# A change to a kernel

A Trainium2 kernel in Tile for eight cores. Each change is traced through the code before it is run; then its result is given, and at the end why.

## The inputs

From the reference program:

~~~python
kernel_name = 'mk_rec_standalone_d1_rec_r8_47feda'
_drawn_inputs = setup_float32
def setup_float32(seed: int=0):
    np.random.seed(seed)
    _w = jnp.asarray
    def _rec_inputs():
        import jax
        import jax.numpy as jnp
        _rk = jax.random.key(0)
        r_x = jax.random.bernoulli(jax.random.fold_in(_rk, 1), 0.0003262, (512, 12288)).astype(jnp.float32)
        return r_x
    r_x = _rec_inputs()
    def _L0_rec_setup():
        import jax, jax.numpy as jnp
        import numpy as np
        B = 256
        IN_DIM = 12288
        H1 = 256
        H2 = 32
        key = jax.random.key(0)
        ks = jax.random.split(key, 7)
        x = (jax.random.uniform(ks[0], (B, IN_DIM), dtype=jnp.float32) < 32.0 / IN_DIM).astype(jnp.float32)
        s1 = 1.0 / np.sqrt(IN_DIM)
        s2 = 1.0 / np.sqrt(H1)
        s3 = 1.0 / np.sqrt(H2)
        return {'x': x, 'W1': jax.random.normal(ks[1], (H1, IN_DIM), dtype=jnp.float32) * s1, 'b1': jax.random.normal(ks[2], (H1,), dtype=jnp.float32) * s1, 'W2': jax.random.normal(ks[3], (H2, H1), dtype=jnp.float32) * s2, 'b2': jax.random.normal(ks[4], (H2,), dtype=jnp.float32) * s2, 'Wout': jax.random.normal(ks[5], (1, H2), dtype=jnp.float32) * s3, 'bout': jax.random.normal(ks[6], (1,), dtype=jnp.float32) * s3}
    _L0_rec_all = _L0_rec_setup()
    _L0_rec_in = {k: v for k, v in _L0_rec_all.items() if k in ('W1', 'b1', 'W2', 'b2', 'Wout', 'bout')}
    del _L0_rec_all
    return {'r_x': r_x, 'L0_rec_W1': _L0_rec_in['W1'], 'L0_rec_b1': _L0_rec_in['b1'], 'L0_rec_W2': _L0_rec_in['W2'], 'L0_rec_b2': _L0_rec_in['b2'], 'L0_rec_Wout': _L0_rec_in['Wout'], 'L0_rec_bout': _L0_rec_in['bout']}
def setup_float32(seed=0):
    import zlib
    import numpy as np
    out = dict(_drawn_inputs(seed))
    spreads = {}
    factors = {'L0_rec_b1': 4.287}
    for name, (base, spread) in spreads.items():
        noise = np.random.default_rng([zlib.crc32(name.encode()), seed]).standard_normal(out[name].shape)
        drawn = base * np.exp(spread * noise) if base else spread * noise
        out[name] = jnp.asarray(drawn.astype(out[name].dtype))
    for name, factor in factors.items():
        out[name] = (out[name] * factor).astype(out[name].dtype)
    return out
def setup_inputs():
    return {k: jnp.asarray(v).astype(jnp.bfloat16) for k, v in setup_float32(0).items()}
~~~

## The kernel

This version passes the check below.

~~~python
from concourse import mybir
import concourse.bass as bass
BF = mybir.dt.bfloat16
F32 = mybir.dt.float32
ALU = mybir.AluOpType
ACT = mybir.ActivationFunctionType
AXL = ("core_a", "core_b", "hbm")
G = [list(range(8))]
UNITS = [64] * 5 + [96, 48, 48]
NX = 8
NM = 5
NR = 6
BR = sum(UNITS[:NR])
CR = BR // 8
N_WARM = 6
def input_shard_spec():
    return {"r_x": (None, AXL), "L0_rec_W1": (None, AXL)}
def kernel(tc, ins, outs):
    nc = tc.nc
    x, w1 = ins["r_x"], ins["L0_rec_W1"]
    b1, w2, b2 = ins["L0_rec_b1"], ins["L0_rec_W2"], ins["L0_rec_b2"]
    wo, bo = ins["L0_rec_Wout"], ins["L0_rec_bout"]
    out = outs[0]
    KS = x.shape[1]
    KG = KS // 4
    NC = KG // 64
    H2 = w2.shape[0]
    S, P = nc.sync, nc.gpsimd
    with tc.sbuf_pool(name="sb", bufs=1) as sb, tc.psum_pool(name="tp", bufs=3) as tp, \
            tc.psum_pool(name="mp", bufs=1) as mp, tc.psum_pool(name="ap", bufs=3) as ap, tc.manual_schedule():
        wn = sb.tile([128, 2, KG], BF, name="wn")
        wb = sb.tile([128, KS], BF, name="wb")
        wc = sb.tile([128, KS], BF, name="wc")
        xn = [sb.tile([128, 2, KG], BF, name=f"xn{i}") for i in range(NX)]
        recv = [sb.tile([128, 8, CR], BF, name=f"recv{h}") for h in range(2)]
        send = sb.tile([128, 2, BR], BF, name="send")
        recv2 = [[sb.tile([128, 8, n], BF, name=f"recv2_{u}_{h}") for h in range(2)] for u, n in enumerate(UNITS[NR:])]
        send2 = [[sb.tile([128, n], BF, name=f"send2_{u}_{h}") for h in range(2)] for u, n in enumerate(UNITS[NR:])]
        ya = sb.tile([CR, 8], BF, name="ya")
        ys = [sb.tile([128, 1], BF, name=f"ys{i}") for i in range(2)]
        w2s = sb.tile([128, 256], BF, name="w2s")
        b1b = sb.tile([128, 2], BF, name="b1b")
        b1f = sb.tile([128, 2], F32, name="b1f")
        b1c = sb.tile([128, 64], BF, name="b1c")
        rows = sb.tile([128, 2, H2 + 1], BF, name="rows")
        sel = sb.tile([128, 128], BF, name="sel")
        zer = sb.tile([128, 512], BF, name="zer")
        warm = sb.tile([1, 1], F32, name="warm")
        ident = sb.tile([128, 128], BF, name="ident")
        wt = [sb.tile([128, NC, 4, 32], F32, name=f"wt{i}") for i in range(2)]
        xt = [sb.tile([128, NC, 2 if i < NM else 2 * (NX - NM), 32], F32, name=f"xt{i}") for i in range(NM + 1)]
        w2t = sb.tile([128, 2, H2 + 1], BF, name="w2t")
        wob = sb.tile([128, H2 + 1], F32, name="wob")
        h1 = [sb.tile([128, 2, 128], BF, name=f"h1_{i}") for i in range(2)]
        junk = [sb.tile([128, H2 + 1], F32, name=f"junk{i}") for i in range(2)]
        xr = x.rearrange("(q j) k -> j q k", j=32)
        w1r = w1[0:64, :].rearrange("(q j) k -> j q k", j=32)
        def blk(e, dst, src, q, qs):
            e.dma_start(out=dst[:, q, :], in_=src[:, qs, :].rearrange("j (g k) -> g j k", g=4))
        xjobs = [(xn[i], xr, q, 2 * i + q) for i in range(NX) for q in range(2)]
        S.dma_start(out=wb[:], in_=w1[128:256, :])
        blk(S, *xjobs[0])
        blk(P, *xjobs[1])
        S.dma_start(out=wc[0:64, :], in_=w1[64:128, :])
        nc.gpsimd.memset(ident[:], 1.0)
        nc.gpsimd.affine_select(out=ident[:], in_=ident[:], compare_op=ALU.is_equal,
                                fill=0.0, base=0, pattern=[[-1, 128]], channel_multiplier=1)
        nc.vector.memset(zer[:], 0.0)
        nc.vector.memset(w2s[:], 0.0)
        nc.vector.memset(wc[64:128, :], 0.0)
        t_hw, t_sw = 1.69, 1.79
        for n, job in enumerate([(wn, w1r, q, q) for q in range(2)] + xjobs[2:]):
            if n == 4:
                S.dma_start(out=w2s[0:H2, :], in_=w2[:, :])
                t_hw += 0.38
            if t_hw + 0.554 <= t_sw + 0.637:
                e, t_hw = S, t_hw + 0.554
            else:
                e, t_sw = P, t_sw + 0.637
            blk(e, *job)
        for t in (rows, sel, h1[0], h1[1]):
            nc.vector.memset(t[:], 0.0)
        nc.vector.memset(sel[0:1, :], 1.0)
        nc.vector.memset(rows[0:1, 0, H2:H2 + 1], 1.0)
        S.dma_start(out=b1b[:], in_=b1[:].rearrange("(h p) -> p h", p=128))
        S.dma_start(out=rows[0:1, 0, 0:H2], in_=b2[:].unsqueeze(0))
        P.dma_start(out=rows[0:1, 1, 0:H2], in_=wo[:, :])
        P.dma_start(out=rows[0:1, 1, H2:H2 + 1], in_=bo[:].unsqueeze(0))
        nc.scalar.copy(warm[:], zer[0:1, 0:1])
        dum = mp.tile([128, 512], F32, name="hs")
        for i in range(N_WARM):
            nc.tensor.matmul(dum[:], zer[:, 0:128], zer[:], start=True, stop=True)
        def transp(dst, src, q=0):
            s = src[:].bitcast(F32).rearrange("p q (i c) -> p q c i", i=32)
            for c in range(0, NC, 3):
                nc.vector.transpose(dst[:, c:c + 3, q:q + 2, :].rearrange("p c q j -> p q c j"), s[:, :, c:c + 3, :])
        def transp_rows(dst, src, q):
            s = src[:].bitcast(F32).rearrange("p q (i c) -> p q c i", i=32)
            for k in range(2):
                nc.vector.transpose(dst[:, :, q + k, :], s[:, k, :, :])
        def view(t):
            return t[:].rearrange("p c q j -> p c (q j)").bitcast(BF).rearrange("p c (r e) -> p c r e", e=2)
        shared = [ya[:]] + [r[:] for rs in [recv] + recv2 for r in rs]
        with tc.collective(replica_groups=G, shared_outs=shared, sems=3 + 2 * (len(UNITS) - NR)) as cc:
            w0v, w1v = view(wt[0]), view(wt[1])
            wbv = wb[:].rearrange("p (m c e) -> p c e m", e=2, c=NC)
            wcv = wc[:].rearrange("p (m c e) -> p c e m", e=2, c=NC)
            ps = []
            for c in range(NC):
                p = (tp, ap)[c % 2].tile([128, 2, 128], BF, name=("tps", "acc")[c % 2])
                for e in range(2):
                    nc.tensor.transpose(p[:, e, :], wbv[:, c, e, :], ident[:])
                ps.append(p)
            transp(xt[0], xn[0])
            for c in range(NC):
                (nc.vector.tensor_copy if c == 4 else nc.scalar.copy)(w1v[:, c, :, :].rearrange("p r e -> p e r"), ps[c][:])
            for c in range(0, NC, 2):
                p = (tp, ap)[c // 2 % 2].tile([128, 2, 2, 64], F32, name=("tps", "acc")[c // 2 % 2])
                for j in range(2):
                    for e in range(2):
                        nc.tensor.matmul(p[:, j, e, :], wcv[:, c + j, e, :], ident[:, 0:64], start=True, stop=True)
                nc.scalar.copy(w0v[:, c:c + 2, 64:128, :].rearrange("p c r e -> p c e r"), p[:])
            transp(wt[0], wn)
            def mm(xv, h, acc, cs=range(NC)):
                wv = view(wt[h])
                for c in cs:
                    for e in range(2):
                        nc.tensor.matmul(acc, wv[:, c, :, e], xv[:, c, :, e], start=(c + e == 0), stop=(c + e == NC))
            b = 0
            for u, n in enumerate(UNITS):
                i, o = min(u, NM), max(b - sum(UNITS[:NM]), 0)
                if u == NM:
                    for k in range(NM, NX):
                        (transp_rows if k > NM else transp)(xt[i], xn[k], 2 * (k - NM))
                elif u:
                    transp(xt[i], xn[u]) if u < NM else None
                if u == len(UNITS) - 1:
                    pw = tp.tile([128, H2 + 1], F32, name="tps")
                    nc.tensor.matmul(pw[:], sel[:], rows[:, 1, :], start=True, stop=True)
                xv = view(xt[i])[:, :, o:o + n, :]
                whole = ap.tile([128, 2, n], F32, name="acc") if u < NR - 1 else None
                for h in (1, 0):
                    acc = whole[:, h, :] if whole is not None else ap.tile([128, n], F32, name="acc")[:]
                    if u or h:
                        mm(xv, h, acc)
                    else:
                        mm(xv, h, acc, range(0, 4))
                        p2 = tp.tile([128, 2, 128], BF, name="tps")
                        for k in range(2):
                            nc.tensor.transpose(p2[:, k, :], w2s[:, 128 * k:128 * (k + 1)], ident[:])
                        mm(xv, h, acc, range(4, NC))
                    if u == NR - 1:
                        nc.scalar.copy(send[:, h, b:b + n], acc)
                    elif u >= NR:
                        v, sm = u - NR, cc.sems[3 + 2 * (u - NR) + h]
                        nc.scalar.copy(send2[v][h][:], acc)
                        inc = cc.remote_dma_broadcast_einops(recv2[v][h][:], send2[v][h][:], remote_sem=sm, repeat="R p c -> S p R c")
                        cc.wait_inc(sm, inc, acquire=[recv2[v][h][:]])
                if whole is not None:
                    nc.scalar.copy(send[:, :, b:b + n], whole[:])
                if u == 0:
                    nc.scalar.copy(w2t[:], p2[:, :, 0:H2 + 1])
                b += n
                if u == NR - 1:
                    for h in (1, 0):
                        inc = cc.remote_dma_broadcast_einops(recv[h][:], send[:, h, :].rearrange("p (s c) -> p s c", s=8),
                                                             remote_sem=cc.sems[h], rearrange="R p S c -> S p R c")
                        cc.wait_inc(cc.sems[h], inc, acquire=[recv[h][:]])
            nc.scalar.copy(wob[:], pw[:])
            nc.vector.tensor_copy(b1f[:], b1b[:])
            nc.vector.tensor_copy(b1c[:], b1b[:, 0:1].to_broadcast([128, 64]))
            def layer2_start(i):
                p3 = tp.tile([128, H2 + 1], F32, name="tps")
                nc.tensor.matmul(p3[:], sel[:], rows[:, 0, :], start=True, stop=False)
                nc.tensor.matmul(p3[:], h1[i][:, 1, :], w2t[:, 1, :], start=False, stop=False)
                return p3
            def layers23(i, p3):
                nc.tensor.matmul(p3[:], h1[i][:, 0, :], w2t[:, 0, :], start=False, stop=True)
                nc.vector.scalar_tensor_tensor(out=junk[i][:], in0=p3[:], scalar=0.0, in1=wob[:],
                                               op0=ALU.max, op1=ALU.mult, accum_out=ys[i][:])
            def sum_part(pool, name, parts, dst, h):
                n = dst.shape[1]
                hs = pool.tile([128, n], F32, name=name)
                if h == 0:
                    nc.tensor.matmul(hs[:], ident[:], b1c[:, 0:n], start=True, stop=False)
                for r, part in enumerate(parts):
                    nc.tensor.matmul(hs[:], ident[:], part, start=(h == 1 and r == 0), stop=(r == 7))
                if h:
                    nc.scalar.activation(dst, hs[:], ACT.Relu, bias=b1f[:, h:h + 1])
                else:
                    nc.vector.tensor_scalar_max(dst, hs[:], 0.0)
            def sum_piece(v, h):
                o = sum(UNITS[NR:NR + v])
                sum_part(ap, "acc", [recv2[v][h][:, r, :] for r in range(8)], h1[1][:, h, o:o + UNITS[NR + v]], h)
            for h, pool, name in ((1, mp, "hs"), (0, mp, "hs2")):
                sum_part(pool, name, [recv[h][:, r, :] for r in range(8)], h1[0][:, h, 0:CR], h)
            sum_piece(0, 1)
            layers23(0, layer2_start(0))
            sum_piece(0, 0)
            inc = cc.remote_dma_broadcast_einops(ya[:].unsqueeze(2), ys[0][0:CR, :], remote_sem=cc.sems[2], repeat="R p f -> S p R f")
            sum_piece(1, 1)
            sum_piece(1, 0)
            layers23(1, layer2_start(1))
            cc.wait_inc(cc.sems[2], inc, acquire=[ya[:]])
        nc.sync.dma_start(out=out[0:BR, :].rearrange("(r p) o -> p (r o)", r=8), in_=ya[:])
        nc.sync.dma_start(out=out[BR:, :], in_=ys[1][0:512 - BR, :])
~~~

## The check

Each version is built for the chip and then run in the instruction-level simulator with its race detector on. The run must end, and the outputs must be finite and agree with the reference within bounds. A version can fail by a data race, a semaphore race, a deadlock, NaN or inf, wrong values, a read of memory that it has not written, or a refusal by the build. The simulator fills memory that was never written with NaN and refuses most reads of bytes that still belong to an earlier tile. Tile gives a tile its slot at its first write; tiles of one tag take their slots in the order in which the code first writes them, while other ready work may be reordered; a deadlock over slots is found when the kernel is built.

## Change 1, to the kernel above

~~~diff
--- before.py
+++ after.py
@@ -69,7 +69,7 @@
         nc.vector.memset(w2s[:], 0.0)
         nc.vector.memset(wc[64:128, :], 0.0)
         t_hw, t_sw = 1.69, 1.79
-        for n, job in enumerate([(wn, w1r, q, q) for q in range(2)] + xjobs[2:]):
+        for n, job in enumerate(xjobs[2:4] + [(wn, w1r, q, q) for q in range(2)] + xjobs[4:]):
             if n == 4:
                 S.dma_start(out=w2s[0:H2, :], in_=w2[:, :])
                 t_hw += 0.38
@@ -91,11 +91,7 @@
         for i in range(N_WARM):
             nc.tensor.matmul(dum[:], zer[:, 0:128], zer[:], start=True, stop=True)
         def transp(dst, src, q=0):
-            s = src[:].bitcast(F32).rearrange("p q (i c) -> p q c i", i=32)
-            for c in range(0, NC, 3):
-                nc.vector.transpose(dst[:, c:c + 3, q:q + 2, :].rearrange("p c q j -> p q c j"), s[:, :, c:c + 3, :])
-        def transp_rows(dst, src, q):
-            s = src[:].bitcast(F32).rearrange("p q (i c) -> p q c i", i=32)
+            s = src[:].bitcast(F32).rearrange("p q (c i) -> p q c i", i=32)
             for k in range(2):
                 nc.vector.transpose(dst[:, :, q + k, :], s[:, k, :, :])
         def view(t):
@@ -103,8 +99,8 @@
         shared = [ya[:]] + [r[:] for rs in [recv] + recv2 for r in rs]
         with tc.collective(replica_groups=G, shared_outs=shared, sems=3 + 2 * (len(UNITS) - NR)) as cc:
             w0v, w1v = view(wt[0]), view(wt[1])
-            wbv = wb[:].rearrange("p (m c e) -> p c e m", e=2, c=NC)
-            wcv = wc[:].rearrange("p (m c e) -> p c e m", e=2, c=NC)
+            wbv = wb[:].rearrange("p (g c i e) -> p c e g i", e=2, c=NC, g=4)
+            wcv = wc[:].rearrange("p (g c i e) -> p c e g i", e=2, c=NC, g=4)
             ps = []
             for c in range(NC):
                 p = (tp, ap)[c % 2].tile([128, 2, 128], BF, name=("tps", "acc")[c % 2])
@@ -113,7 +109,8 @@
                 ps.append(p)
             transp(xt[0], xn[0])
             for c in range(NC):
-                (nc.vector.tensor_copy if c == 4 else nc.scalar.copy)(w1v[:, c, :, :].rearrange("p r e -> p e r"), ps[c][:])
+                (nc.vector.tensor_copy if c == 3 else nc.scalar.copy)(w1v[:, c, :, :].rearrange("p r e -> p e r"), ps[c][:])
+            transp(xt[1], xn[1])
             for c in range(0, NC, 2):
                 p = (tp, ap)[c // 2 % 2].tile([128, 2, 2, 64], F32, name=("tps", "acc")[c // 2 % 2])
                 for j in range(2):
@@ -126,46 +123,46 @@
                 for c in cs:
                     for e in range(2):
                         nc.tensor.matmul(acc, wv[:, c, :, e], xv[:, c, :, e], start=(c + e == 0), stop=(c + e == NC))
-            b = 0
-            for u, n in enumerate(UNITS):
+            starts = [sum(UNITS[:u]) for u in range(len(UNITS))]
+            whole = {}
+            steps = [(0, 1), (1, 1), (0, 0), (1, 0)] + [(u, h) for u in range(2, len(UNITS)) for h in (1, 0)]
+            for u, h in steps:
+                n, b = UNITS[u], starts[u]
                 i, o = min(u, NM), max(b - sum(UNITS[:NM]), 0)
-                if u == NM:
+                if h and u == NM:
                     for k in range(NM, NX):
-                        (transp_rows if k > NM else transp)(xt[i], xn[k], 2 * (k - NM))
-                elif u:
-                    transp(xt[i], xn[u]) if u < NM else None
-                if u == len(UNITS) - 1:
+                        transp(xt[i], xn[k], 2 * (k - NM))
+                elif h and 1 < u < NM:
+                    transp(xt[i], xn[u])
+                if (u, h) == (len(UNITS) - 1, 1):
                     pw = tp.tile([128, H2 + 1], F32, name="tps")
                     nc.tensor.matmul(pw[:], sel[:], rows[:, 1, :], start=True, stop=True)
-                xv = view(xt[i])[:, :, o:o + n, :]
-                whole = ap.tile([128, 2, n], F32, name="acc") if u < NR - 1 else None
-                for h in (1, 0):
-                    acc = whole[:, h, :] if whole is not None else ap.tile([128, n], F32, name="acc")[:]
-                    if u or h:
-                        mm(xv, h, acc)
-                    else:
-                        mm(xv, h, acc, range(0, 4))
-                        p2 = tp.tile([128, 2, 128], BF, name="tps")
-                        for k in range(2):
-                            nc.tensor.transpose(p2[:, k, :], w2s[:, 128 * k:128 * (k + 1)], ident[:])
-                        mm(xv, h, acc, range(4, NC))
-                    if u == NR - 1:
-                        nc.scalar.copy(send[:, h, b:b + n], acc)
-                    elif u >= NR:
-                        v, sm = u - NR, cc.sems[3 + 2 * (u - NR) + h]
-                        nc.scalar.copy(send2[v][h][:], acc)
-                        inc = cc.remote_dma_broadcast_einops(recv2[v][h][:], send2[v][h][:], remote_sem=sm, repeat="R p c -> S p R c")
-                        cc.wait_inc(sm, inc, acquire=[recv2[v][h][:]])
-                if whole is not None:
-                    nc.scalar.copy(send[:, :, b:b + n], whole[:])
-                if u == 0:
-                    nc.scalar.copy(w2t[:], p2[:, :, 0:H2 + 1])
-                b += n
-                if u == NR - 1:
-                    for h in (1, 0):
-                        inc = cc.remote_dma_broadcast_einops(recv[h][:], send[:, h, :].rearrange("p (s c) -> p s c", s=8),
-                                                             remote_sem=cc.sems[h], rearrange="R p S c -> S p R c")
-                        cc.wait_inc(cc.sems[h], inc, acquire=[recv[h][:]])
+                if (u, h) == (0, 0):
+                    p2 = tp.tile([128, 2, 128], BF, name="tps")
+                    for k in range(2):
+                        nc.tensor.transpose(p2[:, k, :], w2s[:, 128 * k:128 * (k + 1)], ident[:])
+                if u < NR - 1:
+                    if h:
+                        whole[u] = ap.tile([128, 2, n], F32, name="acc")
+                    acc = whole[u][:, h, :]
+                else:
+                    acc = ap.tile([128, n], F32, name="acc")[:]
+                mm(view(xt[i])[:, :, o:o + n, :], h, acc)
+                if u < NR - 1:
+                    if not h:
+                        nc.scalar.copy(send[:, :, b:b + n], whole[u][:])
+                    if (u, h) == (1, 0):
+                        nc.scalar.copy(w2t[:], p2[:, :, 0:H2 + 1])
+                elif u == NR - 1:
+                    nc.scalar.copy(send[:, h, b:b + n], acc)
+                    inc = cc.remote_dma_broadcast_einops(recv[h][:], send[:, h, 0:BR].rearrange("p (s c) -> p s c", s=8),
+                                                         remote_sem=cc.sems[h], rearrange="R p S c -> S p R c")
+                    cc.wait_inc(cc.sems[h], inc, acquire=[recv[h][:]])
+                else:
+                    v, sm = u - NR, cc.sems[3 + 2 * (u - NR) + h]
+                    nc.scalar.copy(send2[v][h][:], acc)
+                    inc = cc.remote_dma_broadcast_einops(recv2[v][h][:], send2[v][h][:], remote_sem=sm, repeat="R p c -> S p R c")
+                    cc.wait_inc(sm, inc, acquire=[recv2[v][h][:]])
             nc.scalar.copy(wob[:], pw[:])
             nc.vector.tensor_copy(b1f[:], b1b[:])
             nc.vector.tensor_copy(b1c[:], b1b[:, 0:1].to_broadcast([128, 64]))
~~~

### Trace

1. Hunks in order.
 - DMA list: `xjobs[2:4]` (the two halves of xn[1]) moves ahead of the two wn jobs; `w2s` still goes in at n == 4.
 - `transp`: the F32 view of the source becomes `(c i)` instead of `(i c)`, with one vector transpose per q row; `transp_rows` goes away.
 - `wbv`, `wcv`: `(m c e)` becomes `(g c i e)` viewed as `p c e g i`, so operands taken as `[:, c, e, :]` become three-dimensional.
 - The vector evacuation moves from c == 4 to c == 3; `transp(xt[1], xn[1])` moves ahead of the wc matmuls.
 - The unit loop becomes a step list; `whole` becomes a dict; p2 is written before (0,0)'s matmuls; w2t is copied after (1,0); unit 5 sends each half as soon as it is copied.

2. Job list. KS = 12288/8 = 1536, KG = 384, NC = 384/64 = 6. The old list had 2 + 14 = 16 jobs. The new one has xjobs[2:4] (2), wn (2), xjobs[4:] (12), again 16. xjobs[0] and xjobs[1] are issued above it. No half is lost or repeated, and `w2s` is still loaded once. The sync/gpsimd choice only picks a queue; Tile orders each reader behind its DMA.

3. Do x and W1 still agree on which k sits in which partition? `blk` puts row j, column g*384 + k' at partition g*32 + j. As F32 words a half has 192 positions, and now position f = c*32 + i. After the 32x32 transposes, partition g*32 + i, chunk c, element e holds k = g*384 + c*64 + 2i + e. For g=1, c=2, i=3, e=1 that is 384 + 128 + 6 + 1 = 519.
 `wb[:].rearrange("p (g c i e) -> p c e g i", e=2, c=NC, g=4)` leaves i = 1536/(4*6*2) = 32 and addresses g*384 + c*64 + i*2 + e, which for the same indices is also 519. Output column g*32 + i becomes partition g*32 + i. For g=3, c=5, i=31, e=1: 1152 + 320 + 62 + 1 = 1535, the last column. `wcv` is identical. wn passes through the same `transp` as x. All three W1 sources and x share one permutation, so the contraction is sound.

4. Shapes in `transp`. The source `s[:, k, :, :]` is [128, 6, 32]; the destination `dst[:, :, q + k, :]` is [128, 6, 32] with a chunk stride of 64 words for xt[0..4], 128 for wt, 192 for xt[5]. Both walk c and then 32 elements, so each run of 32 is one block. xt[5] has 6 q rows; calls with q = 0, 2, 4 fill 0..5. wt[0] gets q rows 0 and 1 (r 0..63), and the wc copies fill r 64..127. Nothing in either tile is left unwritten.

5. Is a [128, 4, 32] stationary operand legal? In `nc.tensor.transpose(p[:, e, :], wbv[:, c, e, :], ident[:])` and in the `wcv[:, c + j, e, :]` matmul, steps are 384 over g and 2 over i, which cannot merge into one dimension. The Trainium skill's SBUF page says an operand is a start address with step/count pairs, partitions from dim 0 and each later dim an element step; two free dims fit that four-dimensional form, and 384 fits the 16-bit step. The column count is 4*32 = 128, matching the output's 128 partitions. Whether the builder compares shapes by rank rather than by element count is not visible in the printed lines; this is the one place a refusal could arise.

6. PSUM slots. Banks: tps 3, hs and hs2 1 each, acc 3, total 8, unchanged. The ps tiles take tps for c = 0, 2, 4 and acc for c = 1, 3, 5. The wc tiles follow: c=0 in tps (after ps[0]), c=2 in acc (after ps[1]), c=4 in tps (after ps[2]). Then whole[0] takes acc after ps[3], whole[1] acc after ps[5], p2 tps after ps[4], whole[2] acc after the c=2 wc tile, whole[3] after whole[0].
 Does a cycle arise? ps[3] is freed by the vector copy, which stands behind `transp(xt[0], xn[0])`, which needs only a DMA. whole[0] is freed by the scalar copy at (0,0), and whole[1] by the one at (1,0), both before unit 2 in code. whole[3] is first written at (3,1), after them. At most whole[0] and whole[1] are open together, within three acc slots.
 p2 is freed by the w2t copy at (1,0). pw at (7,1) takes the first wc tile's tps slot, long since copied out. No cycle forms.

7. Engine queues. Vector runs xt[0], the ps[3] copy, xt[1], wt[0], then xt[2] and on. TensorE runs the wb transposes, the wc matmuls, (0,1), (1,1), p2, (0,0), (1,0). (0,1) needs wt[1] and xt[0]; (1,1) needs xt[1]; (0,0) needs wt[0]. Every vector item depends only on DMAs, or on wb's transposes at the head of TensorE's queue. Scalar evacuates ps 0, 1, 2, 4, 5, then the three wc tiles, then send. Nothing waits on something behind itself.

8. Accumulation. Is a partial sum damaged by interleaving? `mm` starts at c=0, e=0 and stops at c + e == 6, which only c=5, e=1 meets. (0,1) closes before (1,1) opens, in another bank. (0,0) then opens in whole[0]'s bank, and by the PSUM page a first matmul clears bits over the bank but not data; the finished h=1 columns get no further matmul. p2's transposes use their own bank, so they do not touch whole[0].

9. Step list. `starts` is 0, 64, 128, 192, 256, 320, 416, 464. xt[1] is transposed early; `1 < u < NM` covers 2, 3, 4; u == 5 covers xn[5..7], only under h == 1, before both halves. Offsets o: unit 5 is 0..95, unit 6 is 96..143, unit 7 is 144..191, all inside xt[5]'s 192 rows. `send[:, :, b:b + n]` is written at h=0 for units 0..4, covering 0..319; unit 5 writes 320..415 per h. All units appear once per h.

10. Early send. At (5,1) the broadcast reads `send[:, 1, 0:BR]`. Its columns 0..319 were written at (0,0) through (4,0), all earlier in code, and 320..415 by the copy directly before it. The later (5,0) scalar copy writes `send[:, 0, 320:416]`, disjoint from the h=1 row, so there is no race. BR = 416, 8 x 52, matching recv's CR = 52.

11. Semaphores. Calls run broadcast sems[1], wait sems[1], broadcast sems[0], wait sems[0], then sems[4], [3], [6], [5], then [2]. Each index is used for one transfer, seven in all, equal to `sems=3 + 2*2`. h=1's wait needs only peers' h=1 broadcasts, which precede their own waits, so no core depends on a peer's later step.

12. Remaining names. `transp_rows` has no caller left. `pw` is made at (7,1) and copied after the loop. `whole[u]` exists before h=0 reads it, since each h=1 step precedes. w2t is written at (1,0), before layer2_start reads it.

13. Weighing. No certain fault was found. The riskiest new access is the three-dimensional stationary operand: its values are closed by the `(g c i e)` view against the `(c i)` view in `transp`, while a builder shape check remains the residual risk. Forecast: the version should pass; if it fails, a build refusal at that operand is the likeliest way.

Verdict before the run: it passes the check (chance of passing: 82 in 100).

### Result

The version was refused by the build.

~~~text
AssertionError: matmul: the stationary operand (lhsT) lowers to [[1536, 128], [384, 4], [2, 32]], which must be a [K, M] pattern with exactly one free dimension (got 3 dims including the partition dim); slice or rearrange lhsT so its free dims merge (the compiler back end: "RHS AP can only have one free dimension")
~~~

## Trying a fix

Step 5 named this operand. `[384, 4]` is `g`, `[2, 32]` is `i`, and `[1536, 128]` is the partition row. One free dimension needs column 12m + 2c + e, so `wbv` and `wcv` return to `(m c e)` and `transp` must match with `(i c)`.

~~~diff
--- before.py
+++ after.py
@@ -92,5 +92,5 @@
             nc.tensor.matmul(dum[:], zer[:, 0:128], zer[:], start=True, stop=True)
         def transp(dst, src, q=0):
-            s = src[:].bitcast(F32).rearrange("p q (c i) -> p q c i", i=32)
+            s = src[:].bitcast(F32).rearrange("p q (i c) -> p q c i", i=32)
             for k in range(2):
                 nc.vector.transpose(dst[:, :, q + k, :], s[:, k, :, :])
@@ -100,6 +100,6 @@
         with tc.collective(replica_groups=G, shared_outs=shared, sems=3 + 2 * (len(UNITS) - NR)) as cc:
             w0v, w1v = view(wt[0]), view(wt[1])
-            wbv = wb[:].rearrange("p (g c i e) -> p c e g i", e=2, c=NC, g=4)
-            wcv = wc[:].rearrange("p (g c i e) -> p c e g i", e=2, c=NC, g=4)
+            wbv = wb[:].rearrange("p (m c e) -> p c e m", e=2, c=NC)
+            wcv = wc[:].rearrange("p (m c e) -> p c e m", e=2, c=NC)
             ps = []
             for c in range(NC):
~~~

The operand becomes one run of 128 with step 12. Partition g*32 + i then holds column g*384 + 12i + 2c + e in x and in all three W1 sources. The per-row transpose has the form that `transp_rows` used before the change. The new step order, PSUM slots and early sends were never reached by the build and could hide a second fault, but their recount shows no cycle or overlap. Chance of passing: 91 in 100.

The patched version passed the check.

The run confirms that the patched version builds and passes the check, new step order and early sends included; it was not run on a chip. The patch cures the fault. It gives up the `(c i)` source order in `transp`, so each 32x32 block is again read with a step of 6 words; the per-row transposes, the step list and the early sends stay. The two hunks were not run apart.

## Why change 1 failed

The deciding rule comes from the build's message: a matmul's stationary operand must be a [K, M] pattern with exactly one free dimension. Before the change the `(m c e)` views met it: m has 128 values at one step of 6·2 = 12 elements. Partition g·32 + i of x, cut by `(i c)`, met the same column, so one free dimension was enough.

On a chip. The build refuses this version, so no program exists and nothing reaches a chip.

The trace in hindsight. Step 5 reached the right place and computed the right pattern: steps 384 and 2 "which cannot merge into one dimension". It then took the general form of an operand, a start address with step/count pairs, as the limit for a matmul's stationary operand, and reduced the doubt to whether "the builder compares shapes by rank". The general form sets no limit particular to lhsT, so it could not close that question. The printed code gave a warning: the old `(m c e)` view yields one free dimension, and so do the stationary operands `ident[:]`, `sel[:]` and `h1[i][:, 1, :]`; no stationary operand before the change had two. The exact rule had to be known from the builder. Step 13 named this operand as the likeliest way to fail but still forecast a pass.

Step 11 says h=1's wait "needs only peers' h=1 broadcasts" as if it held the core; `cc.wait_inc` by default only declares the count. Its conclusion stands. The patched version, which keeps the lines that steps 6 to 10 treat, passed. Step 7's "Every vector item" is true of the items up to the unit loop's transposes, but the later `tensor_scalar_max` and `scalar_tensor_tensor` calls wait for matmuls, which closes no cycle.

To carry over. When a change re-views a matmul's or transpose's stationary operand, lower the slice to step/count pairs and check that its free dimensions merge into exactly one; the general operand form allowing more does not settle it.
